# A change to a kernel

A Trainium2 kernel in raw Bass. Each change is traced through the code before it is run; then its result is given, and at the end why.

## The inputs

From the reference program:

~~~python
kernel_name = 'mk_gnn_resnorm_d2_gnn_r8_3a8b81'
~~~

The reference program's inputs, by name, type and shape:

~~~text
x: float32 [1250, 512]
src: int32 [21250]
dst: int32 [21250]
edge_attr_20: float32 [21250, 20]
edge_attr_3: float32 [21250, 3]
edge_weight: float32 [21250]
L0_gnn_Ws_self: float32 [3, 512, 512]
L0_gnn_Ws_neigh: float32 [3, 512, 512]
L0_gnn_bs: float32 [3, 512]
L1_gnn_W_in2f_s: float32 [128, 128]
L1_gnn_W_in2f_v: float32 [128, 128]
L1_gnn_Wf1: float32 [20, 128]
L1_gnn_bf1: float32 [128]
L1_gnn_Wf2: float32 [128, 768]
L1_gnn_bf2: float32 [768]
L1_gnn_W1_s: float32 [256, 128]
L1_gnn_W1_v: float32 [256, 128]
L1_gnn_W2_s: float32 [128, 128]
L1_gnn_W2_v: float32 [128, 128]
~~~

## The kernel

This version passes the check below. Parts that the changes do not touch are left out, as marked.

~~~python
from contextlib import ExitStack
import concourse.bass as bass
from concourse import mybir
F32 = mybir.dt.float32
F32R = mybir.dt.float32r
BF16 = mybir.dt.bfloat16
I32 = mybir.dt.int32
I16 = mybir.dt.int16
ALU = mybir.AluOpType
ACT = mybir.ActivationFunctionType
AX = mybir.AxisListType
P = 128
LN_EPS = 1e-5
PI = 3.141592653589793
Y0 = (1.0 / (4.0 * PI)) ** 0.5
Y1 = (3.0 / (4.0 * PI)) ** 0.5
REC = 32
C_ONE, C_CUT, C_DIR, C_DST, C_OWN = 20, 21, 22, 25, 26
NF = C_ONE + 1
M_SCALED, M_SA, M_SB, M_VA, M_ALL = 0, 1, 2, 3, 6
N_SUMS = 8
def plan(n_nodes, n_edges):
    nb = -(-n_nodes // P)
    gt = 4
    gsz = gt * P
    groups = (n_edges + nb * (gsz - 1)) // gsz
    groups += 1 - groups % 2
    ep = max(k for k in range(1, P + 1) if n_edges % k == 0)
    return nb, gt, gsz, groups, ep, n_edges // ep
def over_groups(engine, groups, body):
    body(0, 0)
    body(1, 1)
    with engine.Fori(0, (groups - 5) // 2, 1) as i:
        body(2 * i + 2, 0)
        body(2 * i + 3, 1)
    body(groups - 3, 0)
    body(groups - 2, 1)
    body(groups - 1, 0)
def gnn_resnorm(nc, x, src, dst, edge_f, edge_r, edge_w, ws_self, ws_neigh, bs,
                w_in_s, w_in_v, wf1, bf1, w_f2, bf2, w1_s, w1_v, w2_s, w2_v, out):
    N, D = x.shape
    E = src.shape[0]
    LAYERS = ws_self.shape[0]
    C = w_in_s.shape[0]
    K = D // P
    NB, GT, GSZ, G, EP, ET = plan(N, E)
    T = G * GT
    NP = NB * P
    TAIL = N - (NB - 1) * P
    SH = GSZ.bit_length() - 1
    SLICES = [(s, min(s + 512, NP)) for s in range(0, NP, 512)]
    ST = 5
    assert C == P and D == 4 * P and ET % (2 * ST) == 0 and GSZ == 1 << SH and LAYERS == 3
    slots = nc.dram_tensor("edge_slots", (P * T, REC), F32, kind="Internal").ap()
    table = nc.dram_tensor("node_rows", (NP, D), F32, kind="Internal").ap()
    with ExitStack() as ctx:
        def sb(name, shape, dt=F32):
            return ctx.enter_context(nc.sbuf_tensor(name, shape, dt))
        def sem(name):
            return ctx.enter_context(nc.semaphore(name))
        def at(offset, name, shape, dt=F32):
            return nc.alloc_sbuf_tensor_at(name, shape, dt, offset=offset)
        ps = ctx.enter_context(nc.psum_tensor("ps", [P, 8, 512], F32))
        psf = ps[:, :, :].rearrange("p b n -> p (b n)")
        bias = sb("bias", [P, D])
        WIN = sb("WIN", [P, 2, P])
# ... lines 67 to 86 left out
        group_block = sb("group_block", [1, G], I32)
        pair_block = sb("pair_block", [1, G], I32)
# ... lines 89 to 99 left out
        R_AT = -(-nc.sbuf_base // 64) * 64
        R_HT = R_AT + 4 * NB * NP
        R_G = R_HT + 8 * K * NP
        R_WS = R_G + 8 * NB * D
        R_WN = R_WS + 8 * K * D
        R_RAW = R_WN + 8 * K * D
        assert R_RAW + 4 * K * D + 4 * ET <= nc.sbuf_usable_end, (R_RAW + 4 * K * D + 4 * ET, nc.sbuf_usable_end)
        AT = at(R_AT, "AT", [P, NB * NP])
        AT_r = at(R_AT, "AT_r", [P, NB, NP], F32R)
        AT_rounded = AT_r[:, :, :].rearrange("p j n -> p (j n)")
        HT = at(R_HT, "HT", [P, 2, K, NP], F32R)
        S0 = at(R_HT + 4 * K * NP, "S0", [P, K, NP])
        GN = at(R_G, "GN", [P, 2, NB, D], F32R)
        Ws = at(R_WS, "Ws", [P, 2, K, D], F32R)
# ... lines 114 to 131 left out
        w_raw = ht[:, 8 * ET:9 * ET]
        blk_i = ht[:, 9 * ET:10 * ET].bitcast(I32)
        blk_f = ht[:, 10 * ET:11 * ET]
        place_f = ht[:, 11 * ET:12 * ET]
        place_i = ht[:, 12 * ET:13 * ET].bitcast(I32)
        place_lo = ht[:, 13 * ET:14 * ET].bitcast(I32)
        place_hi = ht[:, 14 * ET:15 * ET].bitcast(I32)
        norm = ht[:, 15 * ET:18 * ET]
        SHARE = T // 4
        shares = (x_in[:, :, :].rearrange("p u n -> p (u n)")[:, 0:SHARE * REC],
                  raw[:, :, :].rearrange("p k n -> p (k n)")[:, 0:SHARE * REC],
                  tmp[:, :, :, :].rearrange("p a b n -> p (a b n)")[:, 0:SHARE * REC])
        oh_dst = at(R_WN, "oh_dst", [P, 4, NP], BF16)
        oh_own = at(R_WN + 8 * NP, "oh_own", [P, 2, GT, P], BF16)
        own_distance = at(R_WN + 8 * NP + 4 * GT * P, "own_distance", [P, GT - 1, P], BF16)
        DH = 5
        deg_hots = at(R_WN, "deg_hots", [EP, DH, NP], BF16)
        degrees = tmp[0:1, :, :, :].rearrange("p a b d -> p (a b d)")[:, 0:NP]
        NC = 1024
        counts_sb = x_in[:, :, :].rearrange("p u n -> p (u n)")
        X = at(R_WN, "X", [P, NB, D])
        XT = at(R_HT + 4 * K * NP, "XT", [P, K, NP])
        TAB = at(R_AT + 4 * K * NP, "TAB", [P, K, NP])
        NA = N_SUMS * P
        agg = at(R_AT, "agg", [P, NB * NA])
        o = R_AT + 4 * NB * NA
        WF = at(o, "WF", [P, 2, 4, P], F32R)
        W1 = at(o + 4096, "W1", [P, 2, 2, P])
        W2 = at(o + 6144, "W2", [P, 2, P])
        bf3 = at(o + 7168, "bf3", [3, 4 * P], BF16)
        bf_part = at(o + 8192, "bf_part", [3, 2, 4 * P], BF16)
        rec = at(R_G, "rec", [P, T * REC])
        o = R_G + 4 * T * REC
        wf2_raw = at(o, "wf2_raw", [P, 6 * P])
        wf2 = at(o + 3072, "wf2_scaled", [P, 4, P])
        wf1_part = at(o + 5120, "wf1_part", [P, 2, P], F32R)
        rows = at(R_WS, "rows", [P, 2, GT, D])
# ... lines 169 to 181 left out
        o += -(-4 * GT * NF // 64) * 64
        assert o <= R_HT + 4 * K * NP
        vb = at(o, "vb", [P, 4, 3, P])
        vb_hi = at(o + 48 * P, "vb_hi", [P, 4, 3, P], F32R)
# ... lines 186 to 193 left out
        half_agg = NB * NA // 2
        assert half_agg == K * NP
        agg_t = at(R_HT, "agg_t", [P, 2, 8, P])
        sv = at(R_HT + 8192, "sv", [P, 2, 4, P])
        s_tmp = at(R_HT + 12288, "s_tmp", [P, 2, 3, P])
        s = {name: sem(name) for name in (
            "edges_loaded", "x_loaded_0", "x_loaded_1", "x_loaded_2", "x_loaded_3", "weights_loaded",
            "edge_weights_loaded", "raw_loaded", "bias_loaded", "w_hi", "w_split", "pads_written",
            "consts_made", "zeroed", "sort_step", "counts_ready", "blocks_known", "totals_ready", "edge_copied", "norm_sq",
            "norm_ready", "staged", "scattered_0", "scattered_1", "rec_loaded_0", "rec_loaded_1", "rec_loaded_2", "rec_split",
            "one_hots", "own_abs", "own_hots", "tile_summed", "block_added", "counts_copied", "counts_added", "deg_hots", "deg_summed", "deg_copied", "deg_ready", "inv_ready",
            "max_ready", "max_turned", "many_ready", "h_turned", "ht_hi", "ht_done", "g_ready", "g_hi",
            "g_done", "own_ready", "own_copied", "dense_ready", "mean_ready", "dense_step", "h_ready", "z_ready", "x_turned", "xt_copied", "var_ready", "std_ready", "x1_ready", "table_ready", "table_copied",
            "table_written", "prep", "staged_f", "f_turned", "ft_copied", "hid_ready",
            "hid_abs", "hid_exp", "hid_ln", "hid_done", "w_ready", "msg_ready", "dot_step", "dot_begun", "act_turns", "hid_full", "hid_hi", "vb_hi", "vb_lo", "rec_hi",
            "va_ready", "edges_summed", "agg_added", "agg_zeroed", "at_zeroed", "filter_prep", "idx_copied",
            "turns", "agg_turned", "agg_copied", "s_ready", "s_step", "v_copied", "sv_ready", "o_ready",
            "z_step", "out_ready", "written")}
        gathered = [[sem(f"gathered_{h}_{k}") for k in range(GT)] for h in range(2)]
        block = ctx.enter_context(nc.Block())
        def at_columns(counts, a, z):
            return counts.rearrange("p (j n) -> p j n", j=NB)[:, :, a:z]
        def atleast(eng, semaphore, value):
            if not isinstance(value, int) or value > 0:
                eng.wait_ge(semaphore, value)
        class Chain:
            def __init__(self, eng, semaphore):
                self.eng, self.semaphore, self.n = eng, semaphore, 0
            def __call__(self, instruction):
                instruction.then_inc(self.semaphore, 1)
                self.n += 1
                self.eng.wait_ge(self.semaphore, self.n)
        PREPARED = 11
        SORTED = 24
        HALVES = ET // ST
        @block.sync
        def _(sp):
            sp.dma_start(dst_i, dst.rearrange("(p t) -> p t", p=EP)).then_inc(s["edges_loaded"], 16)
            sp.dma_start(src_i, src.rearrange("(p t) -> p t", p=EP)).then_inc(s["edges_loaded"], 16)
            sp.dma_start(r_raw, edge_r.rearrange("(p t) c -> p (t c)", p=EP)).then_inc(s["edges_loaded"], 16)
            sp.dma_start(w_raw, edge_w.rearrange("(p t) -> p t", p=EP)).then_inc(s["edges_loaded"], 16)
            sp.dma_start(f_raw, edge_f.rearrange("(p t) c -> p (t c)", p=EP)).then_inc(s["edges_loaded"], 16)
            sp.dma_start(raw[:, :, :], ws_neigh[0, :, :].rearrange("(k p) n -> p k n", p=P)).then_inc(s["raw_loaded"], 16)
            def load_x(b, load):
                n = P if b < NB - 1 else TAIL
                sp.dma_start(x_in[0:n, load % 4, :], x[b * P:b * P + n, :]).then_inc(s[f"x_loaded_{load % 4}"], 16)
            for b in range(4):
# ... lines 241 to 268 left out
            with sp.Fori(0, LAYERS - 1, 1) as i:
# ... lines 270 to 273 left out
                sp.wait_ge(s["dense_step"], 2 * NB * i + 2 * NB)
                sp.dma_start(bias[:, :], bs[bass.ds(i + 1, 1), :].to_broadcast([P, D])).then_inc(s["bias_loaded"], 16)
            for b in range(4):
                load_x(b, NB + b)
# ... lines 278 to 293 left out
            for b in range(NB):
                n = P if b < NB - 1 else TAIL
                sp.wait_ge(s["out_ready"], b + 1)
                sp.dma_start(out[b * P:b * P + n, :], X[0:n, b, :]).then_inc(s["written"], 16)
            sp.wait_ge(s["written"], 16 * NB)
        @block.gpsimd
        def _(pool):
            bk = bucket.rearrange("p (b t) -> p b t", b=NB)
# ... lines 302 to 308 left out
                               pattern=[[-1, P]], channel_multiplier=1).then_inc(s["consts_made"], 1)
            pool.affine_select(out=lower[:, :], in_=lower[:, :], compare_op=ALU.is_gt, fill=0.0, base=0,
                               pattern=[[1, P]], channel_multiplier=-1).then_inc(s["consts_made"], 1)
            pool.affine_select(out=sel3[:, :], in_=sel3[:, :], compare_op=ALU.not_equal, fill=1.0, base=0,
                               pattern=[[-1, 3]], channel_multiplier=1).then_inc(s["consts_made"], 1)
            pool.iota(iota_g[:, :, :], pattern=[[1, G], [0, NB]], base=0, channel_multiplier=0,
                      allow_small_or_imprecise_dtypes=True).then_inc(s["consts_made"], 1)
            pool.iota(iota_n[:, :], pattern=[[1, NP]], base=0, channel_multiplier=0).then_inc(s["consts_made"], 1)
            pool.wait_ge(s["pads_written"], 64)
            with pool.Fori(0, HALVES // 2, 1) as i:
                for h in range(2):
                    pool.wait_ge(s["staged"], 4 * i + 2 * h + 2)
                    pool.sem_inc(s["turns"], 1)
                    for k in range(ST):
                        pool.indirect_dma_start(
                            out=slots[:, :], out_offset=bass.IndirectOffsetOnAxis(ap=stage_idx[:, h, k:k + 1], axis=0),
                            in_=stage[:, h, k, :], in_offset=None).then_inc(s[f"scattered_{h}"], 16)
            pool.wait_ge(s["many_ready"], 1)
            pool.wait_ge(s["blocks_known"], 1)
            def add_counts(g, h, counts):
                pool.wait_ge(s["counts_copied"], g + 1)
                atleast(pool, s["counts_added"], g)
                pool.sem_inc(s["turns"], 1)
                b = nc.gpsimd.value_load(group_block[0:1, bass.ds(g, 1)], min_val=0, max_val=NB - 1)
                a = counts[:, bass.ds(b * NP, NC)]
                pool.tensor_tensor(a, a.bitcast(F32), counts_sb[:, h * NC:(h + 1) * NC], ALU.add).then_inc(s["counts_added"], 1)
            too_many = nc.gpsimd.value_load(many[0:1, 0:1], min_val=0, max_val=1)
            with pool.If(too_many):
                pool.memset(at_columns(AT[:, :], 0, NC), 0.0).then_inc(s["at_zeroed"], 1)
                pool.wait_ge(s["at_zeroed"], 1)
                over_groups(pool, G, lambda g, h: add_counts(g, h, AT))
            with pool.Else():
                pool.memset(at_columns(AT_rounded, 0, NC).bitcast(F32), 0.0).then_inc(s["at_zeroed"], 1)
                pool.wait_ge(s["at_zeroed"], 1)
                over_groups(pool, G, lambda g, h: add_counts(g, h, AT_rounded))
            pool.wait_ge(s["rec_split"], 9)
            def copy_index(g, h):
                atleast(pool, s["msg_ready"], 16 * (g - 1))
                pool.tensor_copy(gather_idx[:, h, :], dst_idx[:, bass.ds(g * GT, GT)]).then_inc(s["idx_copied"], 1)
                pool.wait_ge(s["idx_copied"], g + 1)
                pool.sem_inc(s["turns"], 1)
            def gather(h, k):
                pool.indirect_dma_start(
                    out=rows[:, h, k, :], out_offset=None, in_=table[:, :],
                    in_offset=bass.IndirectOffsetOnAxis(ap=gather_idx[:, h, k:k + 1], axis=0),
                ).then_inc(gathered[h][k], 16)
            def edge_group(g, h):
                left = G - 1 - g if isinstance(g, int) else G
                if left >= 1:
                    copy_index(g + 1, 1 - h)
                for k in range(GT):
                    n = g * GT + k
                    if left >= 1:
                        gather(1 - h, k)
                    if k == 1 and left >= 2:
                        pool.wait_ge(s["rec_hi"], 2 * (g + 2) + 1)
                        split_features(g + 2)
                    pool.wait_ge(s["vb_hi"], n + 1)
                    atleast(pool, s["edges_summed"], n - 3)
                    pool.tensor_tensor(vb_lo[:, k, :, :], vb[:, k, :, :], vb_hi[:, k, :, :].bitcast(F32),
                                       ALU.subtract).then_inc(s["vb_lo"], 1)
                    if k == 1 and left >= 1:
                        split_hidden(g + 1, 1 - h)
            def split_features(g):
                pool.tensor_tensor(rec_f[:, :, 2:4, 0:NF],
                                   rec[:, bass.ds(g * GT * REC, GT * REC)].rearrange("p (k u c) -> p k u c", u=1, c=REC)
                                   [:, :, :, 0:NF].to_broadcast([P, GT, 2, NF]),
                                   rec_hi[:, :, :].rearrange("p k (u c) -> p k u c", u=1).bitcast(F32)
                                   .to_broadcast([P, GT, 2, NF]), ALU.subtract).then_inc(s["staged_f"], 1)
            def split_hidden(g, h):
                pool.wait_ge(s["hid_hi"], g + 1)
                pool.tensor_tensor(hid[:, h, 1, :], h_full, hid[:, h, 0, :].bitcast(F32), ALU.subtract
                                   ).then_inc(s["hid_done"], 1)
# ... lines 382 to 395 left out
        def _(act):
# ... lines 397 to 405 left out
            def w_hi(w, n):
                act.wait_ge(s["raw_loaded"], 16 * (n + 1))
                act.activation(w[:, 0, :, :], raw[:, :, :], ACT.Copy).then_inc(s["w_hi"], 1)
            def ht_hi(b, done):
                act.wait_ge(s["h_turned"], done + 1)
                act.activation(HT[:, 0, :, b * P:(b + 1) * P], ps[:, b % 2, :].rearrange("p (k n) -> p k n", k=K),
                               ACT.Copy).then_inc(s["ht_hi"], 1)
            def g_hi(b, done):
                act.wait_ge(s["g_ready"], done + 1)
                act.activation(GN[:, 0, b, :], ps[:, 2 + b % 2, :], ACT.Copy).then_inc(s["g_hi"], 1)
            w_hi(Wn, 0)
            act.wait_ge(s["sort_step"], SORTED)
            def copy_own(b):
                act.wait_ge(s["own_ready"], b + 1)
                act.activation(S0[:, :, b * P:(b + 1) * P], ps[:, 2 + b % 2, :].rearrange("p (k n) -> p k n", k=K),
                               ACT.Copy).then_inc(s["own_copied"], 1)
# ... lines 422 to 428 left out
            act.wait_ge(s["deg_summed"], ET)
            act.activation(degrees, psf[0:1, 2048:2048 + NP], ACT.Copy).then_inc(s["deg_copied"], 1)
            def copy_counts(g, h):
                act.wait_ge(s["tile_summed"], GT * (g + 1))
                atleast(act, s["counts_added"], g - 1)
                act.activation(counts_sb[:, h * NC:(h + 1) * NC], psf[:, 1536 * h:1536 * h + NC], ACT.Copy
                               ).then_inc(s["counts_copied"], 1)
            act.wait_ge(s["rec_split"], 9)
            def own_rows(g, h):
                atleast(act, s["own_hots"], g)
                for k in range(1, GT):
                    act.activation(own_distance[:, k - 1, :], iota_n[:, 0:P], ACT.Abs,
                                   bias=own_f[:, bass.ds(g * GT + k, 1)], scale=-1.0).then_inc(s["own_abs"], 1)
                atleast(act, s["tile_summed"], GT * (g - 1))
                act.wait_ge(s["own_abs"], (GT - 1) * (g + 1))
                act.activation(oh_own[:, h, 1:GT, :], own_distance[:, :, :], ACT.Relu, bias=ones[:, 0:1], scale=-1.0
                               ).then_inc(s["own_hots"], 1)
            def counts_group(g, h):
                left = G - 1 - g if isinstance(g, int) else G
                if left >= 1:
                    own_rows(g + 1, 1 - h)
                copy_counts(g, h)
            own_rows(0, 0)
            over_groups(act, G, counts_group)
            act.wait_ge(s["tile_summed"], T)
# ... lines 454 to 467 left out
            def stage_features(g):
                atleast(act, s["f_turned"], g)
                atleast(act, s["staged_f"], g)
                act.activation(rec_hi[:, :, :],
                               rec[:, bass.ds(g * GT * REC, GT * REC)].rearrange("p (k c) -> p k c", c=REC)[:, :, 0:NF],
                               ACT.Copy).then_inc(s["rec_hi"], 1)
                act.wait_ge(s["rec_hi"], 2 * g + 1)
                act.activation(rec_f[:, :, 0:2, 0:NF], rec_hi[:, :, :].rearrange("p k (u c) -> p k u c", u=1)
                               .bitcast(F32).to_broadcast([P, GT, 2, NF]), ACT.Copy).then_inc(s["rec_hi"], 1)
# ... lines 477 to 490 left out
            def copy_features(g):
                act.wait_ge(s["f_turned"], g + 1)
                atleast(act, s["hid_ready"], g)
                act.activation(f_t, ps[:, 0, :], ACT.Copy).then_inc(s["ft_copied"], 1)
            def hid_1(g):
                act.wait_ge(s["hid_ready"], g + 1)
                act.activation(h_abs, ps[:, 1, :].rearrange("p (u f) -> p u f", f=P), ACT.Abs).then_inc(s["hid_abs"], 1)
                act.wait_ge(s["hid_abs"], g + 1)
                act.activation(h_exp.rearrange("p (u f) -> p u f", f=P), h_abs, ACT.Exp, scale=-1.0).then_inc(s["hid_exp"], 1)
            def hid_2(g):
                act.wait_ge(s["hid_exp"], g + 1)
                act.activation(h_ln, h_exp, ACT.Ln, bias=half[:, :], scale=0.5).then_inc(s["hid_ln"], 1)
            def hid_hi(g, h):
                act.wait_ge(s["hid_full"], g + 1)
                atleast(act, s["w_ready"], GT * (g - 1))
                act.activation(hid[:, h, 0, :], h_full, ACT.Copy).then_inc(s["hid_hi"], 1)
            def gathered_all(g, h):
                return 16 * (g // 2 + 1) if isinstance(g, int) else 8 * g + (16 if h == 0 else 8)
            def begin_dot(g, h, k):
                n = g * GT + k
                act.wait_ge(gathered[h][k], gathered_all(g, h))
                act.sem_inc(s["act_turns"], 1)
                act.activation(dots[:, k, 0, :], rows[:, h, k, P:2 * P], ACT.Copy,
                               scale=rec[:, bass.ds(n * REC + C_DIR, 1)]).then_inc(s["dot_begun"], 1)
            def direct(g, h, k):
                n = g * GT + k
                act.wait_ge(s["msg_ready"], 4 * n + 2)
                act.activation(vb_hi[:, k, :, :], vb[:, k, :, :], ACT.Copy).then_inc(s["vb_hi"], 1)
                for i in range(3):
                    act.activation(msg[:, k, M_VA + i, :], msg[:, k, M_SCALED, :], ACT.Copy,
                                   scale=rec[:, bass.ds(n * REC + C_DIR + i, 1)]).then_inc(s["va_ready"], 1)
            def group(g, h):
                left = G - 1 - g if isinstance(g, int) else G
# ... lines 524 to 553 left out
            def copy_agg(b):
                act.wait_ge(s["agg_turned"], b + 1)
                if b >= 2:
                    act.wait_ge(s["s_ready"], b - 1)
                for u in range(2):
                    act.activation(agg_t[:, b % 2, 4 * u:4 * u + 4, :],
                                   ps[:, u, :].rearrange("p (m n) -> p m n", m=4), ACT.Copy).then_inc(s["agg_copied"], 1)
# ... lines 561 to 579 left out
        def _(dve):
# ... lines 581 to 610 left out
            step(v.tensor_tensor(r_sq, r_raw, r_raw, ALU.mult))
            v.tensor_reduce(norm[:, ET:2 * ET], r3(r_sq), axis=AX.X, op=ALU.add).then_inc(s["norm_sq"], 1)
            dve.wait_ge(s["totals_ready"], 1)
            g_i, g_s = small[:, 1, :].bitcast(I32), small[:, 2, :].bitcast(I32)
# ... lines 615 to 641 left out
            def w_lo(w, n):
                dve.wait_ge(s["w_hi"], n + 1)
                v.tensor_tensor(w[:, 1, :, :], raw[:, :, :], w[:, 0, :, :].bitcast(F32), ALU.subtract).then_inc(s["w_split"], 1)
            def ht_lo(b, u, done):
                dve.wait_ge(s["ht_hi"], done + 1)
                v.tensor_tensor(HT[:, 1, :, bass.ds(b * P, P)], ps[:, u, :].rearrange("p (k n) -> p k n", k=K),
                                HT[:, 0, :, bass.ds(b * P, P)].bitcast(F32), ALU.subtract).then_inc(s["ht_done"], 1)
            def g_lo(b, u, done):
                dve.wait_ge(s["g_hi"], done + 1)
                v.tensor_tensor(GN[:, 1, bass.ds(b, 1), :], ps[:, 2 + u:3 + u, :],
                                GN[:, 0, bass.ds(b, 1), :].bitcast(F32), ALU.subtract).then_inc(s["g_done"], 1)
            def stage_edges(i, h):
                atleast(dve, s[f"scattered_{h}"], 16 * ST * i)
                v.tensor_copy(stage[:, h, :, :].rearrange("p k c -> p (k c)"),
                              E_rec[:, bass.ds((i * 2 + h) * (ST * REC), ST * REC)]).then_inc(s["staged"], 1)
                v.tensor_copy(stage_idx[:, h, :], row_i[:, bass.ds((i * 2 + h) * ST, ST)]).then_inc(s["staged"], 1)
            stage_edges(0, 0)
            stage_edges(0, 1)
# ... lines 660 to 668 left out
            PER = ET // left // DH * DH
            def degree_hots(t, k):
                atleast(dve, s["deg_summed"], t - DH + 1)
                v.tensor_scalar(deg_hots[:, k % DH, :], iota_n[0:EP, :], E_rec[:, bass.ds(t * REC + C_DST, 1)], None,
                                ALU.is_equal).then_inc(s["deg_hots"], 1)
            stage_edges(NB // 2 + 1, 0)
# ... lines 675 to 678 left out
            with v.Fori(1, left, 1) as i:
                for h in range(2):
                    stage_edges(i + NB // 2 + 1, h)
                    for k in range(h * (PER // 2), PER // 2 if h == 0 else PER):
                        degree_hots(i * PER + k, k)
            for k in range(left * PER, ET):
                degree_hots(k, k)
            dve.wait_ge(s["deg_ready"], 1)
            step(v.tensor_scalar(small[:, 8, :], ps[:, 7, 0:NB], 1.0, None, ALU.max))
            v.reciprocal(inv_deg[:, :], small[:, 8, :]).then_inc(s["inv_ready"], 1)
            v.tensor_reduce(small[:, 9, 0:1], small[:, 8, :], axis=AX.X, op=ALU.max).then_inc(s["max_ready"], 1)
            dve.wait_ge(s["max_turned"], 1)
            step(v.tensor_reduce(degree_row[:, :], ps[0:1, 6, 0:P], axis=AX.X, op=ALU.max))
            v.tensor_scalar(many[:, :], degree_row[:, :], 4096.0, None, ALU.is_gt).then_inc(s["many_ready"], 1)
            step(v.tensor_tensor(iota_g[:, :, :], iota_g[:, :, :],
                                 g_end[0:1, :].rearrange("p (a b) -> p a b", a=1).to_broadcast([1, G, NB]), ALU.is_ge))
            step(v.tensor_reduce(blocks_before[:, :], iota_g[:, :, :], axis=AX.X, op=ALU.add))
            v.tensor_scalar(group_block[:, :], blocks_before[:, :], float(NB - 1), None, ALU.min).then_inc(s["blocks_known"], 1)
            dve.wait_ge(s["blocks_known"], 1)
            assert NB <= 16
            step(v.scalar_tensor_tensor(out=pair_block[:, 0:G - 1], in0=group_block[:, 1:G], scalar=16.0,
                                        in1=group_block[:, 0:G - 1], op0=ALU.mult, op1=ALU.add))
            dve.wait_ge(s["many_ready"], 1)
            too_many = v.value_load(many[0:1, 0:1], min_val=0, max_val=1)
            with v.If(too_many):
                v.memset(at_columns(AT[:, :], NC, NP), 0.0).then_inc(s["prep"], 1)
            with v.Else():
                v.memset(at_columns(AT_rounded, NC, NP).bitcast(F32), 0.0).then_inc(s["prep"], 1)
            dve.wait_ge(s["scattered_0"], 16 * ST * (HALVES // 2))
            dve.wait_ge(s["scattered_1"], 16 * ST * (HALVES // 2))
            for i in range(4):
                sh = shares[i % 3].rearrange("p (t c) -> p t c", c=REC)
                dve.wait_ge(s[f"rec_loaded_{i % 3}"], 16 * (i // 3 + 1))
                v.tensor_copy(dst_f[:, i * SHARE:(i + 1) * SHARE], sh[:, :, C_DST]).then_inc(s["rec_split"], 1)
                v.tensor_copy(own_f[:, i * SHARE:(i + 1) * SHARE], sh[:, :, C_OWN]).then_inc(s["rec_split"], 1)
            dve.wait_ge(s["rec_split"], 8)
            v.tensor_copy(dst_idx[:, :], dst_f[:, :]).then_inc(s["rec_split"], 1)
            dve.wait_ge(s["prep"], 1)
            dve.wait_ge(s["g_ready"], NB)
            def one_hots(g, h):
                for k in range(GT):
                    t = g * GT + k
                    atleast(dve, s["tile_summed"], t - 3)
                    v.tensor_scalar(oh_dst[:, k % 4, :], iota_n[:, :], dst_f[:, bass.ds(t, 1)], None,
                                    ALU.is_equal).then_inc(s["one_hots"], 1)
                    if k == 0:
                        v.tensor_scalar(oh_own[:, h, k, :], iota_n[:, 0:P], own_f[:, bass.ds(t, 1)], None,
                                        ALU.is_equal).then_inc(s["one_hots"], 1)
            def add_block(g, h, counts):
                dve.wait_ge(s["tile_summed"], GT * (g + 1))
                atleast(dve, s["block_added"], g)
                b = v.value_load(group_block[0:1, bass.ds(g, 1)], min_val=0, max_val=NB - 1)
                a = counts[:, bass.ds(b * NP + NC, NP - NC)]
                v.tensor_tensor(a, a.bitcast(F32), psf[:, 1536 * h + NC:1536 * h + NP], ALU.add).then_inc(s["block_added"], 1)
            def count_group(g, h, counts):
                one_hots(g, h)
                if not (isinstance(g, int) and g == 0):
                    add_block(g - 1, 1 - h, counts)
            with v.If(too_many):
                over_groups(v, G, lambda g, h: count_group(g, h, AT))
                add_block(G - 1, (G - 1) % 2, AT)
            with v.Else():
                over_groups(v, G, lambda g, h: count_group(g, h, AT_rounded))
                add_block(G - 1, (G - 1) % 2, AT_rounded)
            dve.wait_ge(s["inv_ready"], 1)
            dve.wait_ge(s["own_copied"], NB)
            def combine(l, b):
                dve.wait_ge(s["bias_loaded"], 16 * l + 16)
                dve.wait_ge(s["dense_ready"], l * NB + b + 1)
                pd = 4 + 2 * (b % 2)
                v.scalar_tensor_tensor(out=tmp[:, b % 2, 0, :], in0=ps[:, pd + 1, :], scalar=inv_deg[:, b:b + 1],
                                       in1=bias[:, :], op0=ALU.mult, op1=ALU.add).then_inc(s["dense_step"], 1)
                dve.wait_ge(s["dense_step"], l * (2 * NB) + 2 * b + 1)
                blocks = lambda a: a.rearrange("p (k n) -> p k n", k=K)
                own = S0[:, :, b * P:(b + 1) * P] if isinstance(l, int) and l == 0 else blocks(ps[:, pd, :])
                v.tensor_tensor(blocks(tmp[:, b % 2, 1, :]), blocks(tmp[:, b % 2, 0, :]), own, ALU.add
                                ).then_inc(s["dense_step"], 1)
            dve.wait_ge(s["weights_loaded"], 160)
            c = C ** -0.5
            v.tensor_scalar(WIN[:, :, :], WIN[:, :, :], c, None, ALU.mult).then_inc(s["prep"], 1)
            for i in range(LAYERS - 1):
                w_lo(Wn, 2 * i + 2)
                for b in range(NB):
                    dve.wait_ge(s["h_turned"], NB * i + NB + b - 1 if b >= 2 else NB * i + NB)
                    combine(i, b)
                    if b >= 1:
# ... lines 765 to 770 left out
            for b in range(NB):
# ... lines 772 to 774 left out
                dve.wait_ge(s[f"x_loaded_{load % 4}"], 16 * (load // 4 + 1))
                v.tensor_tensor(X[:, b, :], x_in[:, load % 4, :], tmp[:, b % 2, 1, :], ALU.add).then_inc(s["z_ready"], 1)
                dve.wait_ge(s["z_ready"], b + 1)
                step(v.bn_stats(stats[:, b, :], X[:, b, :]))
                step(v.bn_aggr(mv[:, b, :], stats[:, b, :]))
            v.tensor_scalar(rstd[:, 0, :], mv[:, :, 1], LN_EPS, None, ALU.add).then_inc(s["var_ready"], 1)
            dve.wait_ge(s["std_ready"], 1)
            step(v.reciprocal(rstd[:, 2, :], rstd[:, 1, :]))
# ... lines 783 to 797 left out
            for j, (lo, u, scale) in enumerate(((2 * P, 0, Y1), (0, 0, Y0), (0, 1, Y1 * k3), (2 * P, 1, Y0))):
                v.tensor_scalar(wf2[:, j, :], pair(wf2_raw, lo)[:, u, :], scale, None, ALU.mult).then_inc(s["prep"], 1)
                step(v.tensor_scalar(bf_perm[:, j, :], pair(bf_raw, lo)[:, u, :], scale, None, ALU.mult))
            bfp = bf_perm.rearrange("p j f -> p (j f)")
# ... lines 802 to 808 left out
            v.scalar_tensor_tensor(out=bf3[:, :], in0=bf_rest[:, 1, :], scalar=sel3[:, 2:3], in1=bf_rest[:, 0, :],
                                   op0=ALU.mult, op1=ALU.add).then_inc(s["prep"], 1)
            for wt, scale in ((W1[:, :, :, :], (2 * C) ** -0.5), (W2[:, :, :], c)):
                v.tensor_scalar(wt, wt, scale, None, ALU.mult).then_inc(s["prep"], 1)
            dve.wait_ge(s["prep"], 9)
            v.tensor_copy(WF[:, 0, :, :], wf2[:, :, :]).then_inc(s["prep"], 1)
            dve.wait_ge(s["prep"], 10)
            v.tensor_tensor(WF[:, 1, :, :], wf2[:, :, :], WF[:, 0, :, :].bitcast(F32), ALU.subtract).then_inc(s["prep"], 1)
            def finish_hidden(g):
                dve.wait_ge(s["hid_ln"], g + 1)
                atleast(dve, s["hid_hi"], g)
                atleast(dve, s["hid_done"], g)
                v.scalar_tensor_tensor(out=h_full, in0=ps[:, 1, :], scalar=0.0, in1=h_ln,
                                       op0=ALU.max, op1=ALU.add).then_inc(s["hid_full"], 1)
            finish_hidden(0)
            dve.wait_ge(s["table_written"], 16 * NB)
# ... lines 825 to 827 left out
            def messages(g, h, k):
                n = g * GT + k
                dve.wait_ge(s["w_ready"], n + 1)
                dve.wait_ge(gathered[h][k], 16 * (g // 2 + 1) if isinstance(g, int) else 8 * g + (16 if h == 0 else 8))
                atleast(dve, s["edges_summed"], n - 3)
                atleast(dve, s["va_ready"], 3 * (n - 3))
                atleast(dve, s["vb_lo"], n - 3)
                w = ps[:, 2 + k % 2, :].rearrange("p (m f) -> p m f", m=4)
                r = rows[:, h, k, :].rearrange("p (m f) -> p m f", m=4)
                y = lambda i: rec[:, bass.ds(n * REC + C_DIR + i, 1)]
                cutoff = rec[:, bass.ds(n * REC + C_CUT, 1)]
                v.scalar_tensor_tensor(out=msg[:, k, M_SCALED:M_SA + 1, :], in0=w[:, 0:2, :], scalar=cutoff,
                                       in1=r[:, 0:1, :].to_broadcast([P, 2, P]), op0=ALU.mult, op1=ALU.mult
                                       ).then_inc(s["msg_ready"], 1)
                dve.wait_ge(s["dot_begun"], n + 1)
                v.scalar_tensor_tensor(out=dots[:, k, 1, :], in0=r[:, 2, :], scalar=y(1), in1=dots[:, k, 0, :],
                                       op0=ALU.mult, op1=ALU.add).then_inc(s["dot_step"], 1)
                v.scalar_tensor_tensor(out=vb[:, k, :, :], in0=w[:, 3:4, :].to_broadcast([P, 3, P]), scalar=cutoff,
                                       in1=r[:, 1:4, :], op0=ALU.mult, op1=ALU.mult).then_inc(s["msg_ready"], 1)
                dve.wait_ge(s["dot_step"], 2 * n + 1)
                v.scalar_tensor_tensor(out=dots[:, k, 2, :], in0=r[:, 3, :], scalar=y(2), in1=dots[:, k, 1, :],
                                       op0=ALU.mult, op1=ALU.add).then_inc(s["dot_step"], 1)
                v.tensor_scalar(hot[:, k, :], iota_n[:, 0:P], rec[:, bass.ds(n * REC + C_OWN, 1)], None,
                                ALU.is_equal).then_inc(s["msg_ready"], 1)
                dve.wait_ge(s["dot_step"], 2 * n + 2)
                v.scalar_tensor_tensor(out=msg[:, k, M_SB, :], in0=dots[:, k, 2, :], scalar=cutoff, in1=w[:, 2, :],
                                       op0=ALU.mult, op1=ALU.mult).then_inc(s["msg_ready"], 1)
            two = {}
            def add_sums(g, h):
                dve.wait_ge(s["edges_summed"], GT * (g + 1))
                atleast(dve, s["agg_added"], g)
                if isinstance(g, int):
                    b = v.value_load(group_block[0:1, g:g + 1], min_val=0, max_val=NB - 1)
                elif h == 1:
                    two["blocks"] = v.value_load(pair_block[0:1, bass.ds(g, 1)], min_val=0, max_val=17 * (NB - 1))
                    b = (two["blocks"] & 15).with_bounds(min_val=0, max_val=NB - 1)
                else:
                    b = (two["blocks"] >> 4).with_bounds(min_val=0, max_val=NB - 1)
                a = agg[:, bass.ds(b * NA, NA)]
                v.tensor_tensor(a, a, psf[:, (4 + 2 * h) * 512:(6 + 2 * h) * 512], ALU.add).then_inc(s["agg_added"], 1)
            def edge_group(g, h):
                is_first = isinstance(g, int) and g == 0
                is_last = isinstance(g, int) and g == G - 1
                messages(g, h, 0)
                messages(g, h, 1)
                if not is_last:
                    finish_hidden(g + 1)
                messages(g, h, 2)
                if not is_first:
                    add_sums(g - 1, 1 - h)
                messages(g, h, 3)
            over_groups(v, G, edge_group)
            add_sums(G - 1, (G - 1) % 2)
            def softplus(b):
                dve.wait_ge(s["s_step"], 3 * b + 3)
                dve.wait_ge(s["v_copied"], b + 1)
                if b >= 2:
                    dve.wait_ge(s["o_ready"], b - 1)
                v.scalar_tensor_tensor(out=sv[:, b % 2, 0, :], in0=ps[:, 2 + b % 2, 0:P], scalar=0.0,
                                       in1=s_tmp[:, b % 2, 2, :], op0=ALU.max, op1=ALU.add).then_inc(s["sv_ready"], 1)
            def residual(b):
                dve.wait_ge(s["o_ready"], b + 1)
                po = ps[:, 4 + b % 2, :]
                n = b * 4
                v.tensor_tensor(X[:, b, 0:P], X[:, b, 0:P], po[:, 0:P], ALU.add).then_inc(s["z_step"], 1)
                xv = X[:, b, P:].rearrange("p (f i) -> p i f", i=3)
                v.tensor_tensor(xv, xv, po[:, P:].rearrange("p (i f) -> p i f", i=3), ALU.add).then_inc(s["z_step"], 1)
                dve.wait_ge(s["z_step"], n + 2)
                v.bn_stats(stats[:, b, :], X[:, b, :]).then_inc(s["z_step"], 1)
                dve.wait_ge(s["z_step"], n + 3)
                v.bn_aggr(mv[:, b, :], stats[:, b, :]).then_inc(s["z_step"], 1)
# ... lines 899 to 903 left out
            dve.wait_ge(s["z_step"], 4 * NB)
            v.tensor_scalar(rstd[:, 0, :], mv[:, :, 1], LN_EPS, None, ALU.add).then_inc(s["var_ready"], 1)
            dve.wait_ge(s["std_ready"], 2)
            step(v.reciprocal(rstd[:, 2, :], rstd[:, 1, :]))
# ... lines 908 to 911 left out
        def _(pe):
# ... lines 913 to 917 left out
            mm(ps[0:EP, 7, 0:NB], lower[0:EP, 0:EP], counts, start=True, stop=True)
            mm(ps[:, 7, 16:16 + NB], ones[0:EP, :], counts, start=True, stop=True).then_inc(s["totals_ready"], 1)
            def turn(source, b, ready):
                for f, a in enumerate(source):
                    last = nc.tensor.transpose(ps[:, b % 2, f * P:(f + 1) * P], a, ident[:, :])
                last.then_inc(s[ready], 1)
            split = ((0, 0), (0, 1), (1, 0))
            def rows_times(bank, b, w):
                for j, (x_part, w_part) in enumerate(split):
                    for f in range(K):
                        last = mm(ps[:, bank, :], HT[:, x_part, f, b * P:(b + 1) * P], w[:, w_part, f, :],
                                  start=(j == 0 and f == 0), stop=(j == 2 and f == K - 1))
                return last
            def times_neighbours(b, done):
                pe.wait_ge(s["ht_done"], done + 1)
                atleast(pe, s["g_done"], done - 1)
                rows_times(2 + b % 2, b, Wn).then_inc(s["g_ready"], 1)
            def times_own(b):
                pe.wait_ge(s["w_split"], 2)
                atleast(pe, s["own_copied"], b - 1)
                rows_times(2 + b % 2, b, Ws).then_inc(s["own_ready"], 1)
            pe.wait_ge(s["w_split"], 1)
            for b in range(NB + 1):
# ... lines 941 to 944 left out
                if b >= 1:
                    times_neighbours(b - 1, b - 1)
            def sum_degrees(t, k, first, last):
                pe.wait_ge(s["deg_hots"], t + 1)
                for a, z in SLICES:
                    done = mm(psf[0:1, 2048 + a:2048 + z], ones_bf[0:EP, 0:1], deg_hots[:, k, a:z], start=first, stop=last)
                done.then_inc(s["deg_summed"], 1)
            def some_degrees(first, end):
                with pe.Fori(first, end, 1) as i:
                    for k in range(DH):
                        sum_degrees(i * DH + k, k, False, False)
# ... lines 956 to 961 left out
                times_own(b)
            some_degrees(1 + NB * turns, ET // DH - 1)
            for k in range(DH):
                sum_degrees(ET - DH + k, k, False, k == DH - 1)
            pe.wait_ge(s["deg_copied"], 1)
            for b in range(NB):
                last = mm(ps[:, 7, b:b + 1], degrees[:, b * P:(b + 1) * P], ones[0:1, 0:1], start=True, stop=True)
            last.then_inc(s["deg_ready"], 1)
            pe.wait_ge(s["max_ready"], 1)
            nc.tensor.transpose(ps[0:1, 6, 0:P], small[:, 9, 0:1], ident[:, :]).then_inc(s["max_turned"], 1)
            pe.wait_ge(s["g_done"], NB)
            def count_group(g, h):
                atleast(pe, s["block_added"], g - 1)
                atleast(pe, s["counts_copied"], g - 1)
                for k in range(GT):
                    pe.wait_ge(s["one_hots"], (GT + 1) * g + k + 2)
                    if k == 1:
                        pe.wait_ge(s["own_hots"], g + 1)
                    for a, z in SLICES:
                        last = mm(psf[:, 1536 * h + a:1536 * h + z], oh_own[:, h, k, :], oh_dst[:, k % 4, a:z],
                                  start=(k == 0), stop=(k == GT - 1))
                    last.then_inc(s["tile_summed"], 1)
            over_groups(pe, G, count_group)
            pe.wait_ge(s["many_ready"], 1)
            pe.wait_ge(s["block_added"], G)
            pe.wait_ge(s["counts_added"], G)
            too_many = nc.tensor.value_load(many[0:1, 0:1], min_val=0, max_val=1)
            a_t = AT[:, :].rearrange("p (j n) -> p j n", j=NB)
            def mean_block(bank, b, ready):
                with nc.tensor.If(too_many):
                    for part in range(2):
                        for j in range(NB):
                            last = mm(ps[:, bank, :], a_t[:, j, b * P:(b + 1) * P], GN[:, part, j, :].bitcast(F32),
                                      start=(part == 0 and j == 0), stop=(part == 1 and j == NB - 1))
                    last.then_inc(s[ready], 1)
                with nc.tensor.Else():
                    for part in range(2):
                        for j in range(NB):
                            last = mm(ps[:, bank, :], AT_r[:, j, b * P:(b + 1) * P], GN[:, part, j, :],
                                      start=(part == 0 and j == 0), stop=(part == 1 and j == NB - 1))
                    last.then_inc(s[ready], 1)
            def dense_block(l, b):
                atleast(pe, s["dense_step"], l * (2 * NB) + (2 * b - 2 if b >= 2 else 0))
                if l == 0:
                    mean_block(5 + 2 * (b % 2), b, "dense_ready")
                else:
                    mean_block(5 + 2 * (b % 2), b, "mean_ready")
                    rows_times(4 + 2 * (b % 2), b, Ws).then_inc(s["dense_ready"], 1)
            pe.wait_ge(s["w_split"], 2)
            for i in range(LAYERS - 1):
                def turn_relu(b):
                    pe.wait_ge(s["h_ready"], NB * i + b + 1)
                    pe.wait_ge(s["ht_done"], NB * i + NB + b - 1)
                    turn([tmp[:, b % 2, 0, f * P:(f + 1) * P] for f in range(K)], b, "h_turned")
# ... lines 1016 to 1030 left out
            for b in range(NB + 1):
# ... lines 1032 to 1035 left out
                if b >= 1:
# ... lines 1037 to 1039 left out
                    for f in range(K):
                        last = mm(ps[:, 2 + q % 2, f * P:(f + 1) * P], XT[:, f, q * P:(q + 1) * P],
                                  WIN[:, min(f, 1), :], start=True, stop=True)
                    last.then_inc(s["table_ready"], 1)
            def turn_features(g):
                pe.wait_ge(s["rec_hi"], 2 * g + 2)
                pe.wait_ge(s["staged_f"], g + 1)
                atleast(pe, s["ft_copied"], g)
                for k in range(GT):
                    last = nc.tensor.transpose(ps[:, 0, k * P:(k + 1) * P],
                                               rec_f[:, k, :, :].rearrange("p u c -> p (u c)"), ident[:, :])
                last.then_inc(s["f_turned"], 1)
            def hidden(g):
                pe.wait_ge(s["ft_copied"], g + 1)
                atleast(pe, s["hid_full"], g)
                mm(ps[:, 1, :], WF1[:, :], f_t, start=True, stop=True).then_inc(s["hid_ready"], 1)
            def weights(g, h, k):
                if k == 0:
                    pe.wait_ge(s["hid_done"], g + 1)
                mm(ps[:, 2 + k % 2, :], ones3[:, :], bf3[:, :], start=True, stop=False)
                for j, (h_part, w_part) in enumerate(split):
                    last = mm(ps[:, 2 + k % 2, :], hid[:, h, h_part, k * P:(k + 1) * P], WF[:, w_part, :, :],
                              start=False, stop=(j == 2))
                last.then_inc(s["w_ready"], 1)
            def sums(g, h, k):
                n = g * GT + k
# ... lines 1066 to 1078 left out
            def edge_group(g, h):
                left = G - 1 - g if isinstance(g, int) else G
                for k in range(GT):
                    if k == 2 and left >= 2:
                        turn_features(g + 2)
                    if k == 3 and left >= 2:
                        hidden(g + 2)
                    pe.wait_ge(s["msg_ready"], 4 * (g * GT + k) + 4)
                    if k + 2 < GT:
                        weights(g, h, k + 2)
                    elif left >= 1:
                        weights(g + 1, 1 - h, k + 2 - GT)
                    if k >= 1:
                        sums(g, h, k - 1)
                    elif not (isinstance(g, int) and g == 0):
                        sums(g - 1, 1 - h, GT - 1)
# ... lines 1095 to 1107 left out
            def turn_agg(b):
                if b >= 1:
                    pe.wait_ge(s["agg_copied"], 2 * b)
                for m in range(8):
                    last = nc.tensor.transpose(ps[:, m // 4, (m % 4) * P:(m % 4 + 1) * P], ag[:, b, m, :], ident[:, :])
                last.then_inc(s["agg_turned"], 1)
            def mix(b):
                pe.wait_ge(s["agg_copied"], 2 * b + 2)
                if b >= 2:
                    pe.wait_ge(s["sv_ready"], b - 1)
                a = agg_t[:, b % 2, :, :]
                pb = ps[:, 2 + b % 2, :]
                mm(pb[:, 0:P], W1[:, 0, 0, :], a[:, 0, :], start=True, stop=False)
                mm(pb[:, 0:P], W1[:, 0, 1, :], a[:, 1, :], start=False, stop=True)
                mm(pb[:, P:], W1[:, 1, 0, :], a[:, 2:5, :], start=True, stop=False)
                mm(pb[:, P:], W1[:, 1, 1, :], a[:, 5:8, :], start=False, stop=True).then_inc(s["s_ready"], 1)
            def project(b):
                pe.wait_ge(s["sv_ready"], b + 1)
                if b >= 2:
                    pe.wait_ge(s["z_step"], 4 * (b - 1))
                for m in range(4):
                    last = mm(ps[:, 4 + b % 2, m * P:(m + 1) * P], sv[:, b % 2, m, :], W2[:, min(m, 1), :],
                              start=True, stop=True)
                last.then_inc(s["o_ready"], 1)
            turn_agg(0)
            for b in range(NB + 1):
# ... lines 1134 to 1139 left out
INS = ("x", "src", "dst", "edge_attr_20", "edge_attr_3", "edge_weight",
# ... lines 1141 to 1143 left out
def kernel(**inputs):
# ... lines 1145 to 1149 left out
    for name in INS:
        a = np.ascontiguousarray(inputs[name])
        arrays[f"in_{name}"] = a
        args.append(nc.dram_tensor(f"in_{name}", a.shape, mybir.dt.from_np(a.dtype), kind="ExternalInput").ap())
    shape = inputs["x"].shape
    out = nc.dram_tensor("out", shape, F32, kind="ExternalOutput").ap()
# ... lines 1156 to 1159 left out
~~~

## The check

Each version is built for the chip and then run in the instruction-level simulator with its race detector on. The run must end, and the outputs must be finite and agree with the reference within bounds. A version can fail by a data race, a semaphore race, a deadlock, NaN or inf, wrong values, a read of memory that it has not written, or a refusal by the build. The simulator fills memory that was never written with NaN and refuses most reads of bytes that still belong to an earlier tile. The race detector takes semaphore waits and drains, with what follows from them, as order. Queue order serves between TensorE's matmuls and transposes, except in the row-tile case below; on another engine it does not order a compute instruction's write after an earlier compute instruction's read, whatever the distance. It also counts as data races, when nothing orders them, two engines on one PSUM bank and 32-partition quadrant, reads included; two matmuls from different row tiles of one tiling mode into one bank and quadrant; and two Pool instructions in which different Q7 cores both read or both write the same 16 partitions, the cores being counted from each operand's start partition. A wait on an engine's compute instruction covers its earlier compute instructions. Most reads of SBUF or PSUM bytes last written under another tensor's name are refused, padding included.

## Change 1, to the kernel above

~~~diff
--- before.py
+++ after.py
@@ -147,7 +147,8 @@
         DH = 5
         deg_hots = at(R_WN, "deg_hots", [EP, DH, NP], BF16)
         degrees = tmp[0:1, :, :, :].rearrange("p a b d -> p (a b d)")[:, 0:NP]
-        NC = 1024
+        NC = NP - 512
+        COUNT_SLICES = ((0, 512, 0), (512, NC, 512), (NC, NP, 1024))
         counts_sb = x_in[:, :, :].rearrange("p u n -> p (u n)")
         X = at(R_WN, "X", [P, NB, D])
         XT = at(R_HT + 4 * K * NP, "XT", [P, K, NP])
@@ -216,6 +217,15 @@
         def atleast(eng, semaphore, value):
             if not isinstance(value, int) or value > 0:
                 eng.wait_ge(semaphore, value)
+        def block_of(eng, loaded, g, is_first):
+            if isinstance(g, int):
+                return eng.value_load(group_block[0:1, g:g + 1], min_val=0, max_val=NB - 1)
+            if is_first:
+                loaded["two"] = eng.value_load(pair_block[0:1, bass.ds(g, 1)], min_val=0, max_val=17 * (NB - 1))
+                b = loaded["two"] & 15
+            else:
+                b = loaded["two"] >> 4
+            return b.with_bounds(min_val=0, max_val=NB - 1)
         class Chain:
             def __init__(self, eng, semaphore):
                 self.eng, self.semaphore, self.n = eng, semaphore, 0
@@ -324,12 +334,13 @@
                             out=slots[:, :], out_offset=bass.IndirectOffsetOnAxis(ap=stage_idx[:, h, k:k + 1], axis=0),
                             in_=stage[:, h, k, :], in_offset=None).then_inc(s[f"scattered_{h}"], 16)
             pool.wait_ge(s["many_ready"], 1)
-            pool.wait_ge(s["blocks_known"], 1)
+            pool.wait_ge(s["blocks_known"], 2)
+            loaded = {}
             def add_counts(g, h, counts):
                 pool.wait_ge(s["counts_copied"], g + 1)
                 atleast(pool, s["counts_added"], g)
                 pool.sem_inc(s["turns"], 1)
-                b = nc.gpsimd.value_load(group_block[0:1, bass.ds(g, 1)], min_val=0, max_val=NB - 1)
+                b = block_of(nc.gpsimd, loaded, g, h == 0)
                 a = counts[:, bass.ds(b * NP, NC)]
                 pool.tensor_tensor(a, a.bitcast(F32), counts_sb[:, h * NC:(h + 1) * NC], ALU.add).then_inc(s["counts_added"], 1)
             too_many = nc.gpsimd.value_load(many[0:1, 0:1], min_val=0, max_val=1)
@@ -696,8 +707,10 @@
             v.tensor_scalar(group_block[:, :], blocks_before[:, :], float(NB - 1), None, ALU.min).then_inc(s["blocks_known"], 1)
             dve.wait_ge(s["blocks_known"], 1)
             assert NB <= 16
-            step(v.scalar_tensor_tensor(out=pair_block[:, 0:G - 1], in0=group_block[:, 1:G], scalar=16.0,
-                                        in1=group_block[:, 0:G - 1], op0=ALU.mult, op1=ALU.add))
+            v.scalar_tensor_tensor(out=pair_block[:, 0:G - 1], in0=group_block[:, 1:G], scalar=16.0,
+                                   in1=group_block[:, 0:G - 1], op0=ALU.mult, op1=ALU.add
+                                   ).then_inc(s["blocks_known"], 1)
+            dve.wait_ge(s["blocks_known"], 2)
             dve.wait_ge(s["many_ready"], 1)
             too_many = v.value_load(many[0:1, 0:1], min_val=0, max_val=1)
             with v.If(too_many):
@@ -724,12 +737,13 @@
                     if k == 0:
                         v.tensor_scalar(oh_own[:, h, k, :], iota_n[:, 0:P], own_f[:, bass.ds(t, 1)], None,
                                         ALU.is_equal).then_inc(s["one_hots"], 1)
+            two = {}
             def add_block(g, h, counts):
                 dve.wait_ge(s["tile_summed"], GT * (g + 1))
                 atleast(dve, s["block_added"], g)
-                b = v.value_load(group_block[0:1, bass.ds(g, 1)], min_val=0, max_val=NB - 1)
+                b = block_of(v, two, g, h == 1)
                 a = counts[:, bass.ds(b * NP + NC, NP - NC)]
-                v.tensor_tensor(a, a.bitcast(F32), psf[:, 1536 * h + NC:1536 * h + NP], ALU.add).then_inc(s["block_added"], 1)
+                v.tensor_tensor(a, a.bitcast(F32), psf[:, 1536 * h + 1024:1536 * h + 1536], ALU.add).then_inc(s["block_added"], 1)
             def count_group(g, h, counts):
                 one_hots(g, h)
                 if not (isinstance(g, int) and g == 0):
@@ -852,17 +866,10 @@
                 dve.wait_ge(s["dot_step"], 2 * n + 2)
                 v.scalar_tensor_tensor(out=msg[:, k, M_SB, :], in0=dots[:, k, 2, :], scalar=cutoff, in1=w[:, 2, :],
                                        op0=ALU.mult, op1=ALU.mult).then_inc(s["msg_ready"], 1)
-            two = {}
             def add_sums(g, h):
                 dve.wait_ge(s["edges_summed"], GT * (g + 1))
                 atleast(dve, s["agg_added"], g)
-                if isinstance(g, int):
-                    b = v.value_load(group_block[0:1, g:g + 1], min_val=0, max_val=NB - 1)
-                elif h == 1:
-                    two["blocks"] = v.value_load(pair_block[0:1, bass.ds(g, 1)], min_val=0, max_val=17 * (NB - 1))
-                    b = (two["blocks"] & 15).with_bounds(min_val=0, max_val=NB - 1)
-                else:
-                    b = (two["blocks"] >> 4).with_bounds(min_val=0, max_val=NB - 1)
+                b = block_of(v, two, g, h == 1)
                 a = agg[:, bass.ds(b * NA, NA)]
                 v.tensor_tensor(a, a, psf[:, (4 + 2 * h) * 512:(6 + 2 * h) * 512], ALU.add).then_inc(s["agg_added"], 1)
             def edge_group(g, h):
@@ -977,8 +984,8 @@
                     pe.wait_ge(s["one_hots"], (GT + 1) * g + k + 2)
                     if k == 1:
                         pe.wait_ge(s["own_hots"], g + 1)
-                    for a, z in SLICES:
-                        last = mm(psf[:, 1536 * h + a:1536 * h + z], oh_own[:, h, k, :], oh_dst[:, k % 4, a:z],
+                    for a, z, place in COUNT_SLICES:
+                        last = mm(psf[:, 1536 * h + place:1536 * h + place + z - a], oh_own[:, h, k, :], oh_dst[:, k % 4, a:z],
                                   start=(k == 0), stop=(k == GT - 1))
                     last.then_inc(s["tile_summed"], 1)
             over_groups(pe, G, count_group)
~~~

### Trace

1. The hunks in order.
- NC goes from 1024 to NP - 512, and COUNT_SLICES is new. NC touches counts_sb halves, at_columns and the column split of AT.
- block_of is new. It reads group_block for a Python group and pair_block for a looped one.
- The pool waits blocks_known 2, and add_counts takes its block from block_of with h == 0 as first.
- The pair_block write leaves the sort_step chain and increments blocks_known. The DVE then waits for 2.
- add_block uses block_of with h == 1 as first, and its PSUM columns become 1536h+1024 to 1536h+1536. `two` moves up.
- add_sums uses block_of.
- The PE count matmuls go over COUNT_SLICES.

2. What is NP? The passing code reads `psf[:, 1536 * h + NC:1536 * h + NP]` with NC 1024, and the two halves are 1536 apart, so 1024 < NP <= 1536. Three cases cover it:
- NP 1152: NC 640, slices (0,512,0), (512,640,512), (640,1152,1024).
- NP 1280: NC 768, slices (0,512,0), (512,768,512), (768,1280,1024).
- NP 1536: NC 1024, slices as before.

No slice is empty or wider than 512.

3. Banks of the count matmuls. For h = 0, place 0 is bank 0, place 512 is bank 1 and place 1024 is bank 2. For h = 1, 1536, 2048 and 2560 are banks 3, 4 and 5. Each output starts a bank and holds at most 512 fp32, which meets the Trainium skill's PSUM page: one matmul output within one bank. Each slice opens with start at k == 0 and is alone in its bank, so no group clears another's has_written bits.

4. Do the readers find the columns? ACT copies `psf[:, 1536 * h:1536 * h + NC]`. With NC 768 that is PSUM 0..767, where slices 0 and 1 put count columns 0..767 contiguously. The DVE reads 1024..1535, all 512 columns written by slice 2 from oh_dst columns 768..1279, and adds them at `b * NP + NC` with length NP - NC = 512. Shapes agree and no unwritten PSUM is read.

5. Can ACT and DVE meet in a bank? ACT reads at most 1024 columns from 1536h, banks 0-1 or 3-4. The DVE reads bank 2 or 5. The PE refills half h for group g after `block_added` >= g-1 and `counts_copied` >= g-1, which cover group g-2, the last user of that half. Both readers wait tile_summed >= GT*(g+1). Closed.

6. Do wider writes of banks 2 and 5 hit older data? Degrees used row 0 from column 2048 on, and the PE passes `deg_copied` first. Banks 2 and 3 of g_ready are released by `pe.wait_ge(s["g_done"], NB)`. The own copies precede the degrees copy on ACT, and that wait covers them. Banks 6 and 7 are untouched.

7. AT columns. The pool zeroes 0..NC of each block and adds 0..NC. The DVE zeroes NC..NP, waits prep 1, and adds NC..NP. The border moved in all four through the one name, so the engines stay on disjoint bytes. counts_sb needs 2*NC <= 2048 columns, no more than before. ACT's overwrite of a half waits counts_added >= g-1, the release of group g-2.

8. pair_block's producer. It is written after `dve.wait_ge(s["blocks_known"], 1)`, so group_block has landed, and entry g is gb[g] + 16*gb[g+1]. It now increments blocks_known to 2, and both the DVE and the pool wait for 2 before any load. Could the wait for 1 be met by the wrong increment? The second increment is issued only after that wait passed, and the pool's 2 needs both. No ambiguity. The new pool read of pair_block is thereby ordered.

9. Does taking one step out of the chain break `act.wait_ge(s["sort_step"], SORTED)`? ACT passes that wait before deg_copied, deg_copied leads to deg_ready, and the DVE waits for deg_ready before it reaches the pair_block line. So the 24 steps must all lie earlier, or the passing code would hang. Later chain waits use self.n, which counts only remaining steps. Some DVE, ACT and PE lines are left out; no printed line waits for a later sort_step value.

10. Pool loop by hand. Groups 0 and 1 are Python ints and load group_block[0], [1]. At i = 0, g = 2, h = 0 is first: it loads pair_block[2] and `& 15` gives gb[2]. Then g = 3, h = 1 takes `>> 4`, which is gb[3]. A middle trip i = 5: g = 12 loads entry 12, and g = 13 takes its upper half, gb[13]. The last trip, i = (G-5)/2 - 1, has g = G-5 and G-4, entry G-5, written since 0..G-2 are. Groups G-3, G-2 and G-1 are ints.

11. DVE loop by hand. body(0,0) adds nothing; body(1,1) calls add_block(0,0) as an int. At i = 0, body(2,0) calls add_block(1,1) with a symbolic g: h == 1 is first, entry 1 is loaded, and the low half is gb[1]. body(3,1) calls add_block(2,0), upper half, gb[2]. On the last trip G-6 and G-5 are used. body(G-3,0) calls add_block(G-4,1) as an int, and the final add is G-1. No group is missed or doubled.

12. Is a dictionary value stale across branches? Within each of If and Else the loop body traces its own first call before its second, and int groups do not touch the dictionary. add_sums reuses `two` under the same key, and its h == 1 call reloads it first in each trip. `two` is now defined earlier in the same function, so add_sums still sees it. Bounds: NB <= 12, so the packed value is at most 11 + 176 = 187 = 17*11, and 4 bits hold each index.

13. Operand rules. The pool's tensor_tensor still has SBUF operands only, with cores on their own partitions. The DVE add has one PSUM input. Offsets are whole fp32 elements. Masking and shifting a loaded value existed on the DVE in add_sums; on the pool it is the same kind of register expression, and the Trainium skill does not say anything against it.

14. Could the pool's stronger wait deadlock? The second increment depends on nothing from the pool after the first. No cycle.

15. Weighing: no place leads to a failure. The riskiest new access is the pool's load of pair_block, closed by `pool.wait_ge(s["blocks_known"], 2)`; next is the shifted PSUM slice, closed by place 1024 matching the DVE's read. What remains is an unprinted wait on sort_step or a left-out use of NC. The forecast is that the version passes.

Verdict before the run: it passes the check (chance of passing: 91 in 100).

### Result

The version passed the check.

## Why change 1 passed

A near version failed with a data race:

~~~text
PsumBankConflict: PSUM bank conflict (core 0): DVE READ(ps) and the earlier Activation READ(ps) both use PSUM bank 1, partitions 0-31, and nothing orders them: the earlier instruction is Activation instruction #46 and engine DVE is only synchronized with Activation instructions through #41.
Prior Instruction I-1021 : ACT Activation wait:S[tile_summed]>=4 out=[dt.float32@x_in_set:[[2048, 128], [1, 768]]] in=[dt.float32@ps_set:[[4096, 128], [1, 768]], 0, 1, 0] func=ActivationFunctionType.Copy  update:S[counts_copied]++1
[cut]
~~~

From that version to this one:

~~~diff
--- before.py
+++ after.py
@@ -148,5 +148,6 @@
         deg_hots = at(R_WN, "deg_hots", [EP, DH, NP], BF16)
         degrees = tmp[0:1, :, :, :].rearrange("p a b d -> p (a b d)")[:, 0:NP]
-        NC = 6 * P
+        NC = NP - 512
+        COUNT_SLICES = ((0, 512, 0), (512, NC, 512), (NC, NP, 1024))
         counts_sb = x_in[:, :, :].rearrange("p u n -> p (u n)")
         X = at(R_WN, "X", [P, NB, D])
@@ -743,5 +744,5 @@
                 b = block_of(v, two, g, h == 1)
                 a = counts[:, bass.ds(b * NP + NC, NP - NC)]
-                v.tensor_tensor(a, a.bitcast(F32), psf[:, 1536 * h + NC:1536 * h + NP], ALU.add).then_inc(s["block_added"], 1)
+                v.tensor_tensor(a, a.bitcast(F32), psf[:, 1536 * h + 1024:1536 * h + 1536], ALU.add).then_inc(s["block_added"], 1)
             def count_group(g, h, counts):
                 one_hots(g, h)
@@ -984,6 +985,6 @@
                     if k == 1:
                         pe.wait_ge(s["own_hots"], g + 1)
-                    for a, z in SLICES:
-                        last = mm(psf[:, 1536 * h + a:1536 * h + z], oh_own[:, h, k, :], oh_dst[:, k % 4, a:z],
+                    for a, z, place in COUNT_SLICES:
+                        last = mm(psf[:, 1536 * h + place:1536 * h + place + z - a], oh_own[:, h, k, :], oh_dst[:, k % 4, a:z],
                                   start=(k == 0), stop=(k == GT - 1))
                     last.then_inc(s["tile_summed"], 1)
~~~

The easiest break was the PSUM bank border between the two readers of a count half. ACT copies `psf[:, 1536 * h:1536 * h + NC]` and the DVE adds the rest. Both wait for the same `tile_summed` count; their other waits, `counts_added` and `block_added`, concern earlier groups, and in the printed lines nothing orders the DVE's add after ACT's copy of the same group.

In the near version `NC = 6 * P` is 768. The message's ACT read `[1, 768]` covers columns 0 to 767, banks 0 and 1. The DVE read starts at `1536 * h + NC`; for h = 0 that is column 768, also in bank 1. The message names bank 1, both reads and the missing order. The columns are disjoint, yet the rule goes by bank and quadrant. It stands in the message and on the Trainium skill's PSUM page, which counts reads against reads.

In this version `COUNT_SLICES` puts the last 512 count columns at place 1024, and the DVE reads `1536 * h + 1024:1536 * h + 1536`: bank 2, or bank 5 for h = 1. ACT stays in banks 0-1 or 3-4, since NC is at most 1024. Each matmul slice also stays within one bank. Before the change NC was 1024, itself a bank border.

The block lookup holds too: `pool.wait_ge(s["blocks_known"], 2)` orders the pool's loads after the `pair_block` write.

The trace in hindsight. Step 5 decided it: it asked whether ACT and the DVE can share a bank, and placed ACT in banks 0-1 or 3-4 and the DVE in 2 or 5. One slip is in step 2: "Three cases cover it". Four multiples of 128 lie above 1024 and up to 1536; 1408 is missing, with NC 896 and slices (0,512,0), (512,896,512), (896,1408,1024). It fits the same banks, so nothing changes.

Step 9 rests partly on left-out lines, which hold most of the `step` calls and the definition of `step`. Step 6 leans on partly left-out own copies. The pass settles its doubts about `sort_step`, a left-out use of NC and masking on the pool, for the simulator and the build only; no chip run is shown.

To carry over. When a change moves the column split of a PSUM region read by two engines with no wait between them, check that the split falls on a 512-column fp32 bank border in PSUM, even if both only read and their columns are disjoint.
